# Storing the residual rows early and adding the scaled feed-forward output to them in DRAM with accumulating DMAs

A Trainium2 kernel in raw Bass, reviewed for correctness before it was run.

## The reference

~~~python
import numpy as np
import jax
import jax.numpy as jnp
def _softmax(x, axis=-1):
    return jax.nn.softmax(x, axis=axis)
def _gelu(x):
    return jax.nn.gelu(x, approximate=True)
def _silu(x):
    return jax.nn.silu(x)
def _sigmoid(x):
    return jax.nn.sigmoid(x)
def _layernorm(x, axis=-1, eps=1e-05):
    m = jnp.mean(x, axis=axis, keepdims=True)
    v = jnp.var(x, axis=axis, keepdims=True)
    return (x - m) / jnp.sqrt(v + eps)
def _scatter_add(tgt, idx, src, axis=0):
    return tgt.at[idx].add(src)
def _segment_sum(src, seg, n):
    return jax.ops.segment_sum(src, seg, n)
kernel_name = 'mk_gps_d1_gnn_r8_61579f'
def setup_inputs(seed: int=0):
    np.random.seed(seed)
    _w = jnp.asarray
    def _rec_inputs():
        import jax
        import jax.numpy as jnp
        _gk = jax.random.key(seed)
        x = -0.0003019 + 1 * jax.random.normal(jax.random.fold_in(_gk, 1), (1250, 1024), jnp.float32)
        src = jax.random.randint(jax.random.fold_in(_gk, 2), (40000,), 0, 1250, jnp.int32)
        dst = jax.random.randint(jax.random.fold_in(_gk, 3), (40000,), 0, 1250, jnp.int32)
        _o = jnp.argsort(dst, stable=True)
        src = src[_o]
        dst = dst[_o]
        return (x, src, dst)
    x, src, dst = _rec_inputs()
    def _L0_gnn_setup():
        import jax, jax.numpy as jnp
        import numpy as np
        N = 2500
        E = 40000
        IN = 1024
        HID = 256
        H = 4
        D = HID // H
        OUT = 1024
        EPS = 1e-06
        NEG_SLOPE = 0.2
        key = jax.random.key(seed)
        ks = jax.random.split(key, 8)
        x = jax.random.normal(ks[0], (N, IN), dtype=jnp.float32)
        edge_index = jax.random.randint(ks[1], (2, E), 0, N, dtype=jnp.int64)
        s = 0.02
        return {'x': x, 'edge_index': edge_index, 'rms_w': jnp.ones((IN,), dtype=jnp.float32), 'W_down': jax.random.normal(ks[2], (IN, HID), dtype=jnp.float32) * s, 'Wl': jax.random.normal(ks[3], (HID, HID), dtype=jnp.float32) * s, 'Wr': jax.random.normal(ks[4], (HID, HID), dtype=jnp.float32) * s, 'att': jax.random.normal(ks[5], (H, D), dtype=jnp.float32) * s, 'W_up': jax.random.normal(ks[6], (HID, OUT), dtype=jnp.float32) * s}
    _L0_gnn_all = _L0_gnn_setup()
    _L0_gnn_in = {k: v for k, v in _L0_gnn_all.items() if k in ('rms_w', 'W_down', 'Wl', 'Wr', 'att', 'W_up')}
    del _L0_gnn_all
    def _L0_mix_setup():
        import jax, jax.numpy as jnp
        import numpy as np
        EMBED_DIM = 1024
        NUM_HEADS = 16
        SCALE = (EMBED_DIM // NUM_HEADS) ** (-0.5)
        key = jax.random.key(seed)
        ks = jax.random.split(key, 9)
        B, S, E = (4, 256, EMBED_DIM)
        std = E ** (-0.5)
        x = jax.random.normal(ks[0], (B, S, E), dtype=jnp.float32)
        Wq = jax.random.normal(ks[1], (E, E), dtype=jnp.float32) * std
        bq = jax.random.normal(ks[2], (E,), dtype=jnp.float32) * 0.01
        Wk = jax.random.normal(ks[3], (E, E), dtype=jnp.float32) * std
        bk = jax.random.normal(ks[4], (E,), dtype=jnp.float32) * 0.01
        Wv = jax.random.normal(ks[5], (E, E), dtype=jnp.float32) * std
        bv = jax.random.normal(ks[6], (E,), dtype=jnp.float32) * 0.01
        Wo = jax.random.normal(ks[7], (E, E), dtype=jnp.float32) * std
        bo = jax.random.normal(ks[8], (E,), dtype=jnp.float32) * 0.01
        return {'x': x, 'Wq': Wq, 'bq': bq, 'Wk': Wk, 'bk': bk, 'Wv': Wv, 'bv': bv, 'Wo': Wo, 'bo': bo}
    _L0_mix_all = _L0_mix_setup()
    _L0_mix_in = {k: v for k, v in _L0_mix_all.items() if k in ('Wq', 'bq', 'Wk', 'bk', 'Wv', 'bv', 'Wo', 'bo')}
    del _L0_mix_all
    def _L0_ffn_setup():
        import jax, jax.numpy as jnp
        import numpy as np
        FP4_MAX = 6.0
        FP8_MAX = 448.0
        BLOCK = 16
        _FP4_VALS = jnp.array([0.0, 0.5, 1.0, 1.5, 2.0, 3.0, 4.0, 6.0], dtype=jnp.float32)
        _FP4_MIDS = jnp.array([0.25, 0.75, 1.25, 1.75, 2.5, 3.5, 5.0], dtype=jnp.float32)
        def fp4_global_scale(w):
            return FP8_MAX * FP4_MAX / jnp.max(jnp.abs(w))
        def fake_quant_nvfp4(x, global_scale):
            sh = x.shape
            xb = x.reshape(sh[:-1] + (sh[-1] // BLOCK, BLOCK))
            amax = jnp.max(jnp.abs(xb), axis=-1, keepdims=True)
            sc = jnp.clip(amax / FP4_MAX * global_scale, 0.0, FP8_MAX)
            sc8 = sc.astype(jnp.float8_e4m3fn).astype(jnp.float32)
            dq = sc8 / global_scale
            safe_dq = jnp.where(dq == 0.0, 1.0, dq)
            a = jnp.clip(jnp.abs(xb) / safe_dq, 0.0, FP4_MAX)
            q = jnp.sign(xb) * _FP4_VALS[jnp.digitize(a, _FP4_MIDS)]
            return (q * dq).reshape(sh)
        def nvfp4_linear(x, w, s_in):
            s_w = fp4_global_scale(w)
            xq = fake_quant_nvfp4(x, s_in)
            wq = fake_quant_nvfp4(w, s_w)
            return jnp.einsum('bsh,oh->bso', xq, wq)
        key = jax.random.key(seed)
        ks = jax.random.split(key, 6)
        B, S, H, I = (4, 256, 1024, 512)
        x = jax.random.normal(ks[0], (B, S, H), dtype=jnp.float32)
        gate_w = 0.05 * jax.random.normal(ks[1], (I, H), dtype=jnp.float32)
        up_w = 0.05 * jax.random.normal(ks[2], (I, H), dtype=jnp.float32)
        down_w = 0.05 * jax.random.normal(ks[3], (H, I), dtype=jnp.float32)
        s_in = (FP8_MAX * FP4_MAX / jnp.max(jnp.abs(jax.random.normal(ks[4], (1, H), dtype=jnp.float32)))).reshape(1)
        s_in_down = (FP8_MAX * FP4_MAX / jnp.max(jnp.abs(jax.random.normal(ks[5], (1, I), dtype=jnp.float32)))).reshape(1)
        return {'x': x, 'gate_w': gate_w, 'up_w': up_w, 'down_w': down_w, 's_in': s_in, 's_in_down': s_in_down}
    _L0_ffn_all = _L0_ffn_setup()
    _L0_ffn_in = {k: v for k, v in _L0_ffn_all.items() if k in ('gate_w', 'up_w', 'down_w', 's_in', 's_in_down')}
    del _L0_ffn_all
    return {'x': x, 'src': src, 'dst': dst, 'L0_gnn_rms_w': _L0_gnn_in['rms_w'], 'L0_gnn_W_down': _L0_gnn_in['W_down'], 'L0_gnn_Wl': _L0_gnn_in['Wl'], 'L0_gnn_Wr': _L0_gnn_in['Wr'], 'L0_gnn_att': _L0_gnn_in['att'], 'L0_gnn_W_up': _L0_gnn_in['W_up'], 'L0_mix_Wq': _L0_mix_in['Wq'], 'L0_mix_bq': _L0_mix_in['bq'], 'L0_mix_Wk': _L0_mix_in['Wk'], 'L0_mix_bk': _L0_mix_in['bk'], 'L0_mix_Wv': _L0_mix_in['Wv'], 'L0_mix_bv': _L0_mix_in['bv'], 'L0_mix_Wo': _L0_mix_in['Wo'], 'L0_mix_bo': _L0_mix_in['bo'], 'L0_ffn_gate_w': _L0_ffn_in['gate_w'], 'L0_ffn_up_w': _L0_ffn_in['up_w'], 'L0_ffn_down_w': _L0_ffn_in['down_w'], 'L0_ffn_s_in': _L0_ffn_in['s_in'], 'L0_ffn_s_in_down': _L0_ffn_in['s_in_down']}
def reference(x, src, dst, L0_gnn_rms_w, L0_gnn_W_down, L0_gnn_Wl, L0_gnn_Wr, L0_gnn_att, L0_gnn_W_up, L0_mix_Wq, L0_mix_bq, L0_mix_Wk, L0_mix_bk, L0_mix_Wv, L0_mix_bv, L0_mix_Wo, L0_mix_bo, L0_ffn_gate_w, L0_ffn_up_w, L0_ffn_down_w, L0_ffn_s_in, L0_ffn_s_in_down):
    import jax
    import jax.numpy as jnp
    def _L0_gnn_ref(x, edge_index, rms_w, W_down, Wl, Wr, att, W_up):
        import jax, jax.numpy as jnp
        import numpy as np
        N = 2500
        E = 40000
        IN = 1024
        HID = 256
        H = 4
        D = HID // H
        OUT = 1024
        EPS = 1e-06
        NEG_SLOPE = 0.2
        n = x.shape[0]
        ms = jnp.mean(jnp.square(x), axis=-1, keepdims=True)
        x = x * jax.lax.rsqrt(ms + EPS) * rms_w
        x = x @ W_down
        loop = jnp.arange(n, dtype=edge_index.dtype)
        src = jnp.concatenate([edge_index[0], loop])
        dst = jnp.concatenate([edge_index[1], loop])
        xl = (x @ Wl).reshape(n, H, D)
        xr = (x @ Wr).reshape(n, H, D)
        msg = xl[src] + xr[dst]
        act = jnp.where(msg > 0, msg, NEG_SLOPE * msg)
        e = jnp.einsum('ehd,hd->eh', act, att)
        m = jax.ops.segment_max(e, dst, num_segments=n)
        p = jnp.exp(e - m[dst])
        denom = jax.ops.segment_sum(p, dst, num_segments=n)
        alpha = p / (denom[dst] + 1e-16)
        out = jax.ops.segment_sum(alpha[..., None] * xl[src], dst, num_segments=n)
        out = out.reshape(n, HID)
        return out @ W_up
    def _L0_mix_ref(x, Wq, bq, Wk, bk, Wv, bv, Wo, bo):
        import jax, jax.numpy as jnp
        import numpy as np
        EMBED_DIM = 1024
        NUM_HEADS = 16
        SCALE = (EMBED_DIM // NUM_HEADS) ** (-0.5)
        q = jnp.einsum('bse,fe->bsf', x, Wq) + bq
        k = jnp.einsum('bse,fe->bsf', x, Wk) + bk
        v = jnp.einsum('bse,fe->bsf', x, Wv) + bv
        scores = jnp.einsum('bse,bte->bst', q, k) * SCALE
        out = jnp.einsum('bst,bte->bse', scores, v)
        return jnp.einsum('bse,fe->bsf', out, Wo) + bo
    def _L0_ffn_ref(x, gate_w, up_w, down_w, s_in, s_in_down):
        import jax, jax.numpy as jnp
        import numpy as np
        FP4_MAX = 6.0
        FP8_MAX = 448.0
        BLOCK = 16
        _FP4_VALS = jnp.array([0.0, 0.5, 1.0, 1.5, 2.0, 3.0, 4.0, 6.0], dtype=jnp.float32)
        _FP4_MIDS = jnp.array([0.25, 0.75, 1.25, 1.75, 2.5, 3.5, 5.0], dtype=jnp.float32)
        def fp4_global_scale(w):
            return FP8_MAX * FP4_MAX / jnp.max(jnp.abs(w))
        def fake_quant_nvfp4(x, global_scale):
            sh = x.shape
            xb = x.reshape(sh[:-1] + (sh[-1] // BLOCK, BLOCK))
            amax = jnp.max(jnp.abs(xb), axis=-1, keepdims=True)
            sc = jnp.clip(amax / FP4_MAX * global_scale, 0.0, FP8_MAX)
            sc8 = sc.astype(jnp.float8_e4m3fn).astype(jnp.float32)
            dq = sc8 / global_scale
            safe_dq = jnp.where(dq == 0.0, 1.0, dq)
            a = jnp.clip(jnp.abs(xb) / safe_dq, 0.0, FP4_MAX)
            q = jnp.sign(xb) * _FP4_VALS[jnp.digitize(a, _FP4_MIDS)]
            return (q * dq).reshape(sh)
        def nvfp4_linear(x, w, s_in):
            s_w = fp4_global_scale(w)
            xq = fake_quant_nvfp4(x, s_in)
            wq = fake_quant_nvfp4(w, s_w)
            return jnp.einsum('bsh,oh->bso', xq, wq)
        gate_out = nvfp4_linear(x, gate_w, s_in[0])
        up_out = nvfp4_linear(x, up_w, s_in[0])
        hidden = jax.nn.silu(gate_out) * up_out
        return nvfp4_linear(hidden, down_w, s_in_down[0])
    edge_index = jnp.stack([src, dst])
    xn = _layernorm(x, axis=-1)
    x = x + _L0_gnn_ref(xn, edge_index, L0_gnn_rms_w, L0_gnn_W_down, L0_gnn_Wl, L0_gnn_Wr, L0_gnn_att, L0_gnn_W_up) + _L0_mix_ref(xn[None], L0_mix_Wq, L0_mix_bq, L0_mix_Wk, L0_mix_bk, L0_mix_Wv, L0_mix_bv, L0_mix_Wo, L0_mix_bo)[0]
    x = x + _L0_ffn_ref(_layernorm(x, axis=-1)[None], L0_ffn_gate_w, L0_ffn_up_w, L0_ffn_down_w, L0_ffn_s_in, L0_ffn_s_in_down)[0]
    return x
_drawn_inputs = setup_inputs
def setup_inputs(seed=0):
    import zlib
    import numpy as np
    out = dict(_drawn_inputs(seed))
    spreads = {'L0_gnn_rms_w': (1.0, 0.6)}
    factors = {'L0_gnn_W_down': 8.0,
     'L0_gnn_Wl': 8.0,
     'L0_gnn_Wr': 8.0,
     'L0_gnn_att': 8.0,
     'L0_gnn_W_up': 8.0,
     'L0_mix_bq': 7.938,
     'L0_mix_bk': 8.0,
     'L0_mix_bv': 7.927,
     'L0_mix_bo': 8.0,
     'L0_ffn_gate_w': 8.0,
     'L0_ffn_up_w': 8.0,
     'L0_ffn_down_w': 8.0}
    for name, (base, spread) in spreads.items():
        noise = np.random.default_rng([zlib.crc32(name.encode()), seed]).standard_normal(out[name].shape)
        drawn = base * np.exp(spread * noise) if base else spread * noise
        out[name] = jnp.asarray(drawn.astype(out[name].dtype))
    for name, factor in factors.items():
        out[name] = (out[name] * factor).astype(out[name].dtype)
    return out
~~~

## The kernel before

This version passed the check below.

Parts that the change does not touch are left out, as marked.

~~~python
import math
from contextlib import ExitStack
import concourse.bass as bass
from concourse import mybir
ALU = mybir.AluOpType
ACT = mybir.ActivationFunctionType
AX = mybir.AxisListType
F32 = mybir.dt.float32
BF16 = mybir.dt.bfloat16
I32 = mybir.dt.int32
U8 = mybir.dt.uint8
P = 128
N = 1250
E = 40000
D = 1024
HID = 256
H = 4
DH = HID // H
MR = DH + 1
HR = DH + 2
SLOPE = 0.2
ROW = H * HR
I = 512
C = 10
EARLY = 6
NC = 128
NP = NC * C
LAST_ROWS = N - NC * (C - 1)
EP = 125
KB = D // P
R = 6
CAPS = (54, 41, 38, 36, 34, 33, 32, 30, 28, 26)
SLOTS = max(CAPS)
HALF_ROUND = (H // 2) * MR * (R + 1)
DEG_MAX, KEY_STEP = 1023.0, 2048.0
PAD = 64
DG_HI, DG_LO = 40, 32
TC = E // EP
PIECES = 4
TP = TC // PIECES
FAR = 1.0e30
NOBODY = NP - 1
LN_EPS = 1e-5
RMS_EPS = 1e-6
FP4_MAX, FP8_MAX = 6.0, 448.0
QB = 16
SCALE = (D // 16) ** -0.5
EXPONENT = 0x7F800000
HALF_BIT = 0x00400000
UP = 2.0 ** 22
TIE_UP = 1.0 + 2.0 ** -22
HALF = 512
NH2 = NP // 5
PRODUCTS_AT, GROUP_STEP = 192.0, {"p0c": 2.0}
ROUND_0_AT, ROUND_STEP = 232.0, 8.0
P0_AT, P0_TURNED_AT = 8, 11
LOW, HIGH = range(4), range(4, 8)
GRAM = [(m, 1) for m in (4, 0, 5, 1, 6, 2, 7, 3)] + [(m, 0) for m in (0, 4, 1, 5, 2, 6, 3, 7)]
FROM_HIGH = [(h, m) for h in range(2) for m in (*HIGH, *LOW)]
FROM_LOW = [(0, m) for m in LOW] + [(1, m) for m in LOW] + [(0, m) for m in HIGH] + [(1, m) for m in HIGH]
ORDER = {"p": FROM_HIGH, "kv": FROM_LOW, "t1": FROM_LOW,
         "t2": [(4 * h + m, n) for n in range(2) for h in range(2) for m in range(4)],
         "base": [(c, h) for c in range(EARLY) for h in range(2)]}
TURNED_AFTER = {("lin", 0): (1,), ("gram", 2): (2,), ("gram", 3): (3,), ("gram", 5): (4,), ("gram", 6): (5,), ("gram", 7): (6,),
                ("gram", 10): (7,), ("gram", 14): (8,), ("p", 1): (9,), ("p", 2): (10,), ("p", 3): (11,)}
def rows(c):
    return NC if c < C - 1 else LAST_ROWS
def rounds():
# ... lines 69 to 74 left out
ROUNDS = rounds()
LAST = len(ROUNDS) - 1
LAST_OF = [g for g, (_, _, _, _, last) in enumerate(ROUNDS) if last]
GATHERED = [sum(ROUNDS[i][2] for i in range(g % 4, g + 1, 4)) for g in range(LAST + 1)]
# ... lines 79 to 92 left out
def gps_layer(nc, x, src, dst, rms_w, w_down, wl, wr, att, w_up, wq, bq, wk_t, bk, wv_t, bv,
# ... lines 94 to 101 left out
    with ExitStack() as ctx:
        def sb(name, shape, dt=F32):
            return ctx.enter_context(nc.sbuf_tensor(name, shape, dt))
        def ps(name, shape, dt=F32):
            return ctx.enter_context(nc.psum_tensor(name, shape, dt))
        def sem(name):
            return ctx.enter_context(nc.semaphore(name))
        msg_table = nc.dram_tensor("msg_table", (NP, ROW), F32, kind="Internal").ap()
        src_table = nc.dram_tensor("src_table", (1, E + PAD), I32, kind="Internal").ap()
        csr_dram = nc.dram_tensor("csr_dram", (3, DG_HI * DG_LO), F32, kind="Internal").ap()
        perm_dram = nc.dram_tensor("perm_dram", (NP, 3), F32, kind="Internal").ap()
        xr_table = nc.dram_tensor("xr_table", (NP, H * MR), F32, kind="Internal").ap()
        gnn_dram = nc.dram_tensor("gnn_dram", (NP, HID), F32, kind="Internal").ap()
        gu_dram = nc.dram_tensor("gu_dram", (P, KB, D), BF16, kind="Internal").ap()
        dn_dram = nc.dram_tensor("dn_dram", (P, 4, D), BF16, kind="Internal").ap()
# ... lines 117 to 168 left out
        gs = sb("gs", [P, 3])
        cscale = sb("cscale", [P, 3])
        tot = sb("tot", [DG_HI, 1])
        top_first = sb("top_first", [NC, C, H])
# ... lines 173 to 179 left out
        turned = ps("turned", [P, 4 * HALF])
        tp = turned[:, 0:2 * HALF].rearrange("p (a n) -> p a n", a=2)
        tpb = turned[:, 2 * HALF:].bitcast(BF16).rearrange("p (a n) -> p a n", a=2)
        receiver = turned[0:NC, 0:H * MR].rearrange("p (h d) -> p h d", d=MR)
        m4 = turned[0:NC, 4 * HALF - R * H * MR:].rearrange("p (j h d) -> p j h d", j=R, d=MR)
        x_in = [sem(f"x_in{c}") for c in range(C)]
        wd_in, rms_in, wlr_in = sem("wd_in"), sem("rms_in"), sem("wlr_in")
        edges_in = sem("edges_in")
        consts_in = sem("consts_in")
        src_copied = sem("src_copied")
        csr_out, csr_in = sem("csr_out"), sem("csr_in")
        rank_done, perm_out, perm_in = sem("rank_done"), sem("perm_out"), sem("perm_in")
        xr_out, xr_in = sem("xr_out"), sem("xr_in")
        gnn_out_sem, gnn_in = sem("gnn_out"), [sem("gnn_in0"), sem("gnn_in1")]
        w_in = [sem("w_in0"), sem("w_in1")]
        table_out = sem("table_out")
        vb_in = sem("vb_in")
        bo_in = sem("bo_in")
        tail_w_in = sem("tail_w_in")
        wt_out = [sem("wt_out0"), sem("wt_out1")]
        stored = sem("stored")
        neigh_in = sem("neigh_in")
        xg_in = [sem(f"xg_in{i}") for i in range(4)]
        pool_const = sem("pool_const")
        pool_step = sem("pool_step")
        dve_step = sem("dve_step")
        stats_done = sem("stats_done")
        rstd_done = sem("rstd_done")
        xhat_done = sem("xhat_done")
        wd_scaled, watt_done = sem("wd_scaled"), sem("watt_done")
        xt_tp, xt_taken = sem("xt_tp"), sem("xt_taken")
        digits_done, hist_read = sem("digits_done"), sem("hist_read")
        tot_done, off_done, csr_done = sem("tot_done"), sem("off_done"), sem("csr_done")
        flag_in, flag_all = sem("flag_in"), sem("flag_all")
        order_done, over_done = sem("order_done"), sem("over_done")
        sort_const, sort_count, sort_sum, sort_row, sort_part, sort_place, sort_src, sort_pick, sort_put, sorted_src = (
            sem(f"sort_{k}") for k in ("const", "count", "sum", "row", "part", "place", "src", "pick", "put", "done"))
        sort_dve, over_tick = sem("sort_dve"), sem("over_tick")
        over_edge, over_near, over_idx, over_xg, over_z, over_e, over_dve = (
            sem(f"over_{k}") for k in ("edge", "near", "idx", "xg", "z", "e", "dve"))
# ... lines 220 to 229 left out
        gnn_norm = sem("gnn_norm")
        gt_tp, gt_taken = sem("gt_tp"), sem("gt_taken")
        ln2_done = sem("ln2_done")
        act_step = sem("act_step")
        x2_full, x2_taken = sem("x2_full"), sem("x2_taken")
        stats2_done, rstd2_done = sem("stats2_done"), sem("rstd2_done")
        q_done, q_tp, q_taken = sem("q_done"), sem("q_tp"), sem("q_taken")
        gu_full, silu_done, hid_done = sem("gu_full"), sem("silu_done"), sem("hid_done")
        h_done, h_tp, h_taken = sem("h_done"), sem("h_tp"), sem("h_taken")
        down_full, y_done = sem("down_full"), sem("y_done")
        base = xhat
        bias_bc = base[:, C - 1, :]
        tail_mem = round_mem
        silu = [tail_mem[0:NC, i * I:(i + 1) * I] for i in range(2)]
        ln2 = [tail_mem[0:NC, (1 + i) * D:(2 + i) * D] for i in range(2)]
        qa = tail_mem[0:NC, 3 * D:4 * D]
        x_last = tail_mem[0:LAST_ROWS, 3 * D:4 * D]
        hidden = tail_mem[0:NC, 4 * D:4 * D + I]
        q_bf = [tail_mem[0:NC, (9 + i) * I:(10 + i) * I].bitcast(BF16) for i in range(2)]
        q_t = [tail_mem[:, (11 + i) * I:(12 + i) * I].bitcast(BF16).rearrange("p (k n) -> p k n", k=KB) for i in range(2)]
        h_bf = [tail_mem[0:NC, 13 * I + i * 256:13 * I + (i + 1) * 256].bitcast(BF16) for i in range(2)]
        h_t = [tail_mem[:, 14 * I + i * 256:14 * I + (i + 1) * 256].bitcast(BF16).rearrange("p (k n) -> p k n", k=4)
               for i in range(2)]
        base_at = [xhat_t[:, :, c * NC:(c + 1) * NC] for c in range(C)]
        gnn_tr = xr_sb[:, :, :].rearrange("p c f -> p (c f)")[:, 0:2 * NP].rearrange("p (k n) -> p k n", k=2)
        NB = (D + I) // QB
        blocks_of = tail_mem[0:NC, 15 * I:15 * I + 8 * NB].rearrange("p (a b) -> p a b", a=8)
        squares = tail_mem[0:NC, 15 * I + 8 * NB:16 * I + 8 * NB].bitcast(BF16)
        tail_max, tail_g = blocks_of[:, 0], blocks_of[:, 1]
        tail_factors = [(blocks_of[:, 4 + 2 * i], blocks_of[:, 5 + 2 * i]) for i in range(2)]
        gnn_out = [xr_sb[:, c, 0:HID] for c in range(C)]
        running = [acc_sb[:, c, 0:H * MR] for c in range(C)]
        gnn_nat = [acc_sb[:, c, 0:HID] for c in range(C)]
        wgu_sb = wslot[1][:, :].bitcast(BF16).rearrange("p (k d) -> p k d", k=KB)
        wdn_sb = wslot[0][:, 0:4 * I].bitcast(BF16).rearrange("p (k d) -> p k d", k=4)
        wup_sb = wslot[0][:, 4 * I:4 * I + 2 * D].rearrange("p (k d) -> p k d", k=2)
        behind = (R + 1) * ROW
        wt = xg_mem[:, behind:behind + D]
        wq_bf = [xg_mem[:, behind + D + i * I:behind + D + (i + 1) * I].bitcast(BF16) for i in range(2)]
        wt_stage = [prod_mem[:, i * I:(i + 1) * I].bitcast(BF16) for i in range(2)]
        blk_max = [xg_mem[:, behind + 2 * D:behind + 2 * D + 256], blk_max_1]
        qs = m_mem[:, 2688:2688 + 6 * 64].rearrange("p (a b) -> p a b", a=6)
        w_factors = (qs[:, 2], qs[:, 3])
        row_junk = m_mem[:, 0:NP // 4].bitcast(BF16)
        dst_i = m_mem[0:EP, 320:320 + TC].bitcast(I32)
        digit = m_mem[0:EP, 640:640 + 2 * TC].bitcast(I32).rearrange("p (a t) -> p a t", a=2)
        digit_f = xg_mem[0:EP, 4160:4160 + TC].bitcast(BF16).rearrange("p (a t) -> p a t", a=2)
        iota_i = m_mem[0:NC, 1280:1280 + 64].bitcast(I32)
        iota_f = m_mem[0:NC, 1344:1344 + 64]
        iota_b = m_mem[0:NC, 1408:1408 + 32].bitcast(BF16)
        hist = m_mem[0:DG_HI, 1440:1472]
        hist_inc = m_mem[0:DG_HI, 1472:1504]
# ... lines 282 to 341 left out
        def _(sp):
# ... lines 343 to 366 left out
            for q in range(12):
# ... lines 368 to 378 left out
                if q == 2:
                    sp.wait_ge(acc_taken["act"], taken[index_of["lin", 0]])
                    sp.dma_start(xr_table.rearrange("(c p) f -> p c f", p=NC), xr_sb[:]).then_inc(xr_out, 16)
                    sp.dma_start(msg_table.rearrange("(c p) f -> p c f", p=NC), acc_sb[:]).then_inc(table_out, 16)
                if q == 3:
                    sp.wait_ge(perm_out, 16 * C)
# ... lines 385 to 400 left out
                if q < 8:
                    sp.dma_start(gu_dram[:, :, q * P:(q + 1) * P], st.rearrange("p (k o) -> p k o", k=KB)).then_inc(wt_out[q % 2], 16)
                else:
                    d = q - 8
                    sp.dma_start(dn_dram[:, :, d * 2 * P:(d + 1) * 2 * P],
# ... lines 406 to 408 left out
                sp.dma_start(view(n), uses[n][1]).then_inc(w_in[n % 2], 16)
                if n == 8:
                    sp.wait_ge(acc_taken["dve"], taken[index_of["kv", 15]])
                    sp.dma_start(bias_bc, bo.rearrange("(a d) -> a d", a=1).to_broadcast([P, D])).then_inc(bo_in, 16)
            sp.wait_ge(acc_full, read_by[10])
            sp.wait_ge(wt_out[0], 16 * 6)
            sp.wait_ge(wt_out[1], 16 * 6)
            sp.dma_start(wdn_sb, dn_dram).then_inc(tail_w_in, 16)
            sp.dma_start(wgu_sb, gu_dram).then_inc(tail_w_in, 16)
            sp.dma_start(wup_sb, w_up.rearrange("(k p) d -> p k d", p=P)).then_inc(tail_w_in, 16)
            sp.wait_ge(acc_full, index_of["bias", 1] + 1)
            for c in range(C - 1):
                sp.dma_start(base[:, c, :], x[c * NC:(c + 1) * NC, :]).then_inc(x_in[c], 16)
            sp.wait_ge(mul_done, LAST + 1)
            sp.dma_start(x_last, x[(C - 1) * NC:N, :]).then_inc(x_in[C - 1], 16)
            sp.wait_ge(gnn_out_sem, 16 * C)
            for i, cs in enumerate((slice(0, 2), slice(2, C))):
                sp.dma_start(acc_sb[:, cs, 0:HID], gnn_dram.rearrange("(c p) f -> p c f", p=NC)[:, cs, :]).then_inc(gnn_in[i], 16)
            for c in range(C):
                sp.wait_ge(y_done, c + 1)
                n = rows(c)
                sp.dma_start(out[c * NC:c * NC + n, :], base[0:n, c, :]).then_inc(stored, 16)
            sp.wait_ge(stored, 16 * C)
        @block.gpsimd
        def _(pool):
            steps = [0]
            def step(ins):
                steps[0] += 1
                ins.then_inc(pool_step, 1)
                pool.wait_ge(pool_step, steps[0])
            def gather(g):
                c, j0, n, _, _ = ROUNDS[g]
                if g >= 4:
                    pool.wait_ge(mul_done, g - 3)
                for j in range(n):
                    if j == 4 and g >= 3:
                        rescale(g - 3)
                    pool.indirect_dma_start(xg[g % 4][:, j, :], None, msg_table,
                                            bass.IndirectOffsetOnAxis(idx[:, c, j0 + j:j0 + j + 1], 0)).then_inc(xg_in[g % 4], 16)
            def largest_weight(n):
# ... lines 449 to 451 left out
            step(nc.gpsimd.affine_select(out=ident[:], in_=ident[:], compare_op=ALU.not_equal, fill=1.0,
                                         base=0, pattern=[[-1, P]], channel_multiplier=1))
            nc.gpsimd.tensor_copy(identb[:], ident[:]).then_inc(pool_const, 1)
            step(nc.gpsimd.memset(tri[:], 1.0))
            nc.gpsimd.affine_select(out=tri[:], in_=tri[:], compare_op=ALU.is_gt, fill=0.0, base=0,
                                    pattern=[[1, DG_HI]], channel_multiplier=-1).then_inc(pool_const, 1)
            nc.gpsimd.iota(iota_i, pattern=[[1, 64]], base=0, channel_multiplier=0).then_inc(pool_const, 1)
            nc.gpsimd.iota(node_i, pattern=[[NC, C]], base=0, channel_multiplier=1).then_inc(pool_const, 1)
            nc.gpsimd.memset(eps_col[:], LN_EPS)
            nc.gpsimd.memset(minus_half[:], -0.5).then_inc(pool_const, 1)
            nc.gpsimd.memset(ones32, 1.0).then_inc(pool_const, 1)
            nc.gpsimd.memset(xhat[:, C - 1, :], 0.0).then_inc(pool_const, 1)
            nc.gpsimd.memset(acc_sb[:], 1.0).then_inc(pool_const, 1)
            nc.gpsimd.iota(key_node_i, pattern=[[1, DG_LO]], base=0, channel_multiplier=DG_LO).then_inc(pool_const, 1)
            step(nc.gpsimd.memset(far_col[:], 0.0))
            nc.gpsimd.affine_select(out=far_col[:], in_=far_col[:], compare_op=ALU.is_gt, fill=FAR, base=LAST_ROWS,
                                    pattern=[[0, 1]], channel_multiplier=-1).then_inc(pool_const, 1)
            nc.gpsimd.memset(tick[:], 1.0).then_inc(over_tick, 1)
# ... lines 470 to 492 left out
            with pool.If(unordered > 0):
                pool.wait_ge(sort_count, 1)
                nc.gpsimd.iota(is_node.bitcast(I32), pattern=[[1, N]], base=0, channel_multiplier=0).then_inc(sort_const, 1)
                nc.gpsimd.memset(before, 1.0).then_inc(sort_const, 1)
                pool.wait_ge(sort_const, 2)
# ... lines 498 to 547 left out
                if g >= 1:
                    pool.wait_ge(sum_done, g)
                pool.wait_ge(e_done, g + 1)
                nc.gpsimd.tensor_tensor(halves_of[g % 3][:, :, :, n].rearrange("p i (h d) -> p i h d", d=MR),
                                        running[c].rearrange("p (i h d) -> p i h d", i=2, d=MR),
                                        pz[:, g % 2, n, :].rearrange("p (i h) -> p i h", i=2).unsqueeze(3).to_broadcast([NC, 2, H // 2, MR]),
                                        ALU.mult).then_inc(rescaled, 1)
            pool.wait_ge(wq_tp, 12)
            pool.wait_ge(colsum_done, 1)
            for g in range(1, LAST + 1):
                gather(g)
                if g - 5 in LAST_OF:
                    send_attention(LAST_OF.index(g - 5))
            for g in range(LAST - 2, LAST + 1):
                rescale(g)
            for c in range(C):
                if LAST_OF[c] + 5 > LAST:
                    send_attention(c)
            for c in range(C):
                pool.wait_ge(stats2_done, c + 1)
                nc.gpsimd.tensor_tensor(rstd[:, c:c + 1], small[:, c:c + 1], minus_half[:, 0:1], ALU.pow).then_inc(rstd2_done, 1)
        @block.tensor
        def _(pe):
            done = [0]
            def group(kind, i, products, behind=None):
                n = index_of[kind, i]
                assert n == done[0]
                done[0] += 1
                if n >= 4:
                    pe.wait_ge(acc_taken[groups[n - 4][2]], taken[n - 4])
                for nth, (o, a, b, first, last) in enumerate(products):
                    if behind and nth == behind[0]:
                        pe.wait_ge(behind[1], behind[2])
                    if first is None:
                        mm = nc.tensor.transpose(o(acc[:, n % 4, :]), a, b)
                    else:
                        mm = nc.tensor.matmul(o(acc[:, n % 4, :]), a, b, start=first, stop=last)
                mm.then_inc(acc_full, 1)
            def count_receivers(q):
                pe.wait_ge(digits_done, q + 1)
# ... lines 588 to 593 left out
            for c in range(C):
                pe.wait_ge(xhat_done, c + 1)
                for h in range(2):
# ... lines 597 to 599 left out
                    for k in range(4):
                        kk = 4 * h + k
                        mm = nc.tensor.transpose(tp[:, h, k * NC:(k + 1) * NC], xhat[:, c, kk * P:(kk + 1) * P],
                                                 ident[0:NC, 0:NC])
                    mm.then_inc(xt_tp, 1)
# ... lines 605 to 623 left out
            for c in range(C):
                if c == 2:
                    pe.wait_ge(tot_done, 1)
                    pe.wait_ge(pool_const, 10)
                    nc.tensor.matmul(tp[0:DG_HI, 1, 0:1], tri, tot[:], start=True, stop=True).then_inc(off_done, 1)
                    turn_weights(0, 1)
                pe.wait_ge(acc_taken["act"], taken[index_of["hid", 2 * (c // 2) + 1]])
# ... lines 631 to 639 left out
            def sum_places():
                pe.wait_ge(order_done, 1)
                unordered = pe.value_load(flags_i[0:1, 0:1], min_val=0, max_val=1)
                with pe.If(unordered > 0):
# ... lines 644 to 648 left out
                    pe.wait_ge(sort_part, 1)
                    nc.tensor.matmul(tp[0:EP, 0, 0:N - 2 * HALF], before, place_of[:, 2 * HALF:N], start=True, stop=True).then_inc(sort_sum, 1)
                    pe.wait_ge(sort_part, 2)
            turn_due("lin", 0)
# ... lines 653 to 696 left out
            for i in range(16):
                if i in (0, 8):
                    pe.wait_ge(acc_taken["dve"], taken[index_of["p", 7 if i == 0 else 15]])
                mul("kv", i, 5, mat_b)
            for i in range(16):
                if i in (0, 8):
                    pe.wait_ge(acc_taken["dve"], taken[index_of["kv", 11 if i == 0 else 15]])
                mul("t1", i, 7, mat_a)
            for i in range(16):
                if i in (0, 8):
                    pe.wait_ge(acc_taken["act"], taken[index_of["t1", 11 if i == 0 else 15]])
                halves_in("t2", i, 9)
                to, nb = ORDER["t2"][i]
# ... lines 710 to 720 left out
            def x2(c):
# ... lines 722 to 724 left out
                elif c >= 2:
                    pe.wait_ge(x2_taken, c - 1 if c <= 4 else c)
                pe.wait_ge(gt_taken, c + 1)
                for h in range(2):
# ... lines 729 to 737 left out
            def turn_attention(c):
                if c >= 2:
                    pe.wait_ge(gt_taken, c - 1)
                pe.wait_ge(gnn_in[0 if c < 2 else 1], 16)
                for k in range(2):
                    mm = nc.tensor.transpose(tp[:, c % 2, k * NC:(k + 1) * NC], gnn_nat[c][:, k * P:(k + 1) * P], ident[0:NC, 0:NC])
                mm.then_inc(gt_tp, 1)
            def turn_q(c):
                pe.wait_ge(q_done, c + 1)
# ... lines 747 to 751 left out
            def gate_up(c):
# ... lines 753 to 755 left out
                else:
                    pe.wait_ge(x2_taken, 4)
                for h in range(2):
                    for k in range(KB):
# ... lines 760 to 762 left out
            def down(c):
# ... lines 764 to 770 left out
                if c >= 1:
                    pe.wait_ge(y_done, c)
                else:
                    pe.wait_ge(gt_taken, C)
                for h in range(2):
                    for k in range(4):
                        mm = nc.tensor.matmul(tp[0:NC, h, :], h_t[c % 2][:, k, 0:NC], wdn_sb[:, k, h * HALF:(h + 1) * HALF],
                                              start=(k == 0), stop=(k == 3))
                mm.then_inc(down_full, 1)
            for c in range(C):
                turn_attention(c)
# ... lines 782 to 811 left out
        def _(act):
# ... lines 813 to 824 left out
            def take_attention(c):
                act.wait_ge(gt_tp, c + 1)
                nc.scalar.copy(gnn_tr[:, :, c * NC:(c + 1) * NC],
                               tp[:, c % 2, 0:2 * NC].rearrange("p (k n) -> p k n", k=2)).then_inc(gt_taken, 1)
            def piece(q):
                act.wait_ge(wq_tp, q + 1)
# ... lines 831 to 837 left out
            def take(n):
# ... lines 839 to 845 left out
                elif kind == "lr":
# ... lines 847 to 851 left out
                    nc.scalar.activation(xr_sb[:, i, :].rearrange("p (h d) -> p h d", d=MR)[:, :, 1:MR],
                                         a[0:NC, HID:2 * HID].rearrange("p (h d) -> p h d", d=DH), ACT.Copy,
                                         scale=rrms[:, i:i + 1]).then_inc(t, 1)
                elif kind == "lin":
                    for c in range(C):
# ... lines 857 to 870 left out
                elif kind == "base":
                    c, h = ORDER["base"][i]
                    act.wait_ge(acc_full, index_of["base", ORDER["base"].index((c, 1))] + 1)
                    nc.scalar.copy(base_at[c][:, 4 * h:4 * h + 4, :], a.rearrange("p (k n) -> p k n", k=4)).then_inc(t, 1)
                elif kind == "t2":
                    to, nb = ORDER["t2"][i]
                    nc.scalar.activation(mat_a[:, to, nb * HALF:(nb + 1) * HALF], a, ACT.Copy, scale=SCALE).then_inc(t, 1)
            for c in range(C):
                for h in range(2):
                    act.wait_ge(xt_tp, 2 * c + h + 1)
                    nc.scalar.copy(xhat_t[:, 4 * h:4 * h + 4, c * NC:(c + 1) * NC],
                                   tp[:, h, 0:4 * NC].rearrange("p (k n) -> p k n", k=4)).then_inc(xt_taken, 1)
                if c % 2:
                    if c == 1:
                        act.wait_ge(rms_in, 16)
                        act.wait_ge(wd_in, 16)
                        for k in range(KB):
                            nc.scalar.activation(wd_sb[:, k, :], wd_sb[:, k, :], ACT.Copy, scale=rms_col[:, k:k + 1]).then_inc(wd_scaled, 1)
                    take(index_of["hid", c - 1])
                    take(index_of["hid", c])
# ... lines 891 to 912 left out
            with act.If(rounds_over > 0):
                with act.Fori(0, rounds_over) as r:
                    for c in range(C):
                        act.wait_ge(over_z, r * C + (c + 1))
                        nc.scalar.activation(pz[:, 0], z[:, 0], ACT.Exp, scale=-1.0).then_inc(over_e, 1)
                act.wait_ge(over_done, 1)
            for g, (c, _, slots, first, _) in enumerate(ROUNDS):
# ... lines 920 to 922 left out
                for h in range(H):
                    ins = nc.scalar.activation(pz[:, g % 2, 0:slots + 1, h], z[:, g % 3, 0:slots + 1, h], ACT.Exp, scale=-1.0,
                                               bias=z[:, (g + 1) % 3, top_slot(g + 1), h:h + 1])
                ins.then_inc(e_done, 1)
                act.wait_ge(e_done, g + 1)
                for h in range(H):
                    if h == H // 2:
                        if g >= 1:
                            act.wait_ge(sum_done, g)
                        else:
                            act.wait_ge(wt_out[0], 16 * 6)
                            act.wait_ge(wt_out[1], 16 * 6)
                    to = halves_of[g % 3][:, h // 2, (h % 2) * MR:(h % 2 + 1) * MR, :]
                    for j in range(slots):
                        ins = nc.scalar.activation(to[:, :, j], xg[g % 4][:, j, h * HR + 1:(h + 1) * HR], ACT.Copy, scale=pz[:, g % 2, j, h:h + 1])
                ins.then_inc(mul_done, 1)
            for n in due("act", None):
                take(n)
            def deviation(c):
                act.wait_ge(x2_taken, c + 1)
                step(nc.scalar.activation(mean_var[:, c, 0:1], less_mean[:, c:c + 1], ACT.Copy, scale=-1.0 / D))
                step(nc.scalar.activation(squares, base[:, c, :], ACT.Square, bias=mean_var[:, c, 0:1],
                                          accum_out=mean_var[:, c, 1:2]))
                nc.scalar.activation(small[:, c:c + 1], mean_var[:, c, 1:2], ACT.Identity, scale=1.0 / D,
                                     bias=eps_col[:, 0:1]).then_inc(stats2_done, 1)
            def turn_over(c):
                act.wait_ge(q_tp, c + 1)
                if c >= 2:
                    act.wait_ge(gu_full, c - 1)
                nc.scalar.copy(q_t[c % 2][:, :, 0:NC], tpb[:, 0, :].rearrange("p (k n) -> p k n", k=KB)[:, :, 0:NC]).then_inc(q_taken, 1)
            for c in range(4):
                take_attention(c)
            deviation(0)
            take_attention(4)
            take_attention(5)
            normalize(0)
            deviation(1)
            take_attention(6)
            take_attention(7)
            normalize(1)
            take_attention(8)
            take_attention(9)
            deviation(2)
            deviation(3)
            for k in range(-1, C + 2):
                if 0 <= k + 1 < C:
                    turn_over(k + 1)
                if 2 <= k + 2 < C:
                    normalize(k + 2)
                c = k - 2
                if 0 <= c < C:
                    act.wait_ge(h_tp, c + 1)
                    if c >= 2:
                        act.wait_ge(down_full, c - 1)
                    nc.scalar.copy(h_t[c % 2][:, :, 0:NC], tpb[:, 1, 0:4 * P].rearrange("p (k n) -> p k n", k=4)[:, :, 0:NC]).then_inc(h_taken, 1)
                c = k + 1
                if 0 <= c < C:
                    act.wait_ge(gu_full, c + 1)
                    if c >= 2:
                        act.wait_ge(hid_done, c - 1)
                    nc.scalar.activation(silu[c % 2], acc[0:NC, 2, :], ACT.Silu, scale=cscale[0:NC, 0:1]).then_inc(silu_done, 1)
                if 4 <= k + 4 < C:
                    deviation(k + 4)
        @block.vector
        def _(dve):
            steps = [0]
            def step(ins):
                steps[0] += 1
                ins.then_inc(dve_step, 1)
                dve.wait_ge(dve_step, steps[0])
            def scales(amax, g, factors, temps):
                sc8, inv = factors
                e, magic = temps
                if g.shape[1] == 1:
                    step(nc.vector.tensor_scalar(sc8, amax, 1.0 / FP4_MAX, g, ALU.mult, ALU.mult))
                else:
                    step(nc.vector.scalar_tensor_tensor(sc8, amax, 1.0 / FP4_MAX, g, ALU.mult, ALU.mult))
                step(nc.vector.tensor_scalar(sc8, sc8, FP8_MAX, 0.0, ALU.min, ALU.max))
                step(nc.vector.tensor_scalar(e.bitcast(I32), sc8.bitcast(I32), EXPONENT, None, ALU.bitwise_and))
                step(nc.vector.tensor_scalar(magic, e, 2.0 ** -6, 1.5 * 2.0 ** 20, ALU.max, ALU.mult))
# ... lines 1003 to 1086 left out
            def weight_end(n):
                dve.wait_ge(wq_done, 4 * n + 4)
                s = s_in_bc[:, 0:1] if n < 2 else s_in_bc[:, 1:2]
                step(nc.vector.tensor_scalar(cscale[:, n:n + 1], gs[:, n:n + 1], s, None, ALU.mult))
                nc.vector.reciprocal(cscale[:, n:n + 1], cscale[:, n:n + 1]).then_inc(w_quantized, 1)
            dve.wait_ge(consts_in, 80)
            dve.wait_ge(wlr_in, 32)
# ... lines 1094 to 1251 left out
            with dve.If(rounds_over > 0):
                seq = [0]
                def link(ins, r):
                    seq[0] += 1
                    ins.then_inc(over_dve, 1)
                    dve.wait_ge(over_dve, seq[0] if r is None else r * LINKS + (3 + seq[0]))
                LINKS = 16 * C
                dve.wait_ge(xr_in, 16 * C)
# ... lines 1260 to 1298 left out
            def tail_scales(k):
# ... lines 1300 to 1303 left out
                if k - 1 >= 0:
                    c = k - 1
                    dve.wait_ge(silu_done, c + 1)
                    nc.vector.scalar_tensor_tensor(hidden, acc[0:NC, 3, :], cscale[0:NC, 1:2], silu[c % 2], ALU.mult, ALU.mult).then_inc(hid_done, 1)
                    dve.wait_ge(hid_done, c + 1)
                    ins = block_max(tail_max[:, D // QB:], hidden)
# ... lines 1310 to 1328 left out
            def add_up(c):
                n = rows(c)
                dve.wait_ge(x_in[c], 32)
                last = nc.vector.tensor_tensor(base[0:n, c, :], x_last if c == C - 1 else base[:, c, :], bias_bc[0:n, :], ALU.add)
                if c < EARLY:
                    step(last)
                    dve.wait_ge(acc_taken["act"], taken[index_of["base", ORDER["base"].index((c, 1))]])
                    b = base[:, c, :].rearrange("p (k n) -> p k n", k=KB)
                    last = nc.vector.tensor_tensor(b, base_at[c], b, ALU.add)
                step(last)
            def residual(c):
                dve.wait_ge(x2_full, c + 1)
                b = x2_bank(c)
                both = base[:, c, :].rearrange("p (a b) -> p a b", a=2)
                nc.vector.scalar_tensor_tensor(both, acc[0:NC, b:b + 2, :], 1.0, both, ALU.mult, ALU.add,
                                               accum_out=less_mean[:, c:c + 1]).then_inc(x2_taken, 1)
            def finish(c):
                dve.wait_ge(down_full, c + 1)
                nc.vector.scalar_tensor_tensor(base[:, c, :].rearrange("p (a b) -> p a b", a=2), tp[0:NC, 0:2, :],
                                               cscale[0:NC, 2:3], base[:, c, :].rearrange("p (a b) -> p a b", a=2),
                                               ALU.mult, ALU.add).then_inc(y_done, 1)
            dve.wait_ge(xr_in, 16 * C)
            step(add_receiver(0))
# ... lines 1352 to 1368 left out
                if g >= 1:
                    close(g - 1)
            close(LAST)
            for n in due("dve", None):
                take(n)
            dve.wait_ge(acc_taken["dve"], count["dve"])
            for c in (*range(EARLY - 2), *range(EARLY, C - 1), *range(max(0, EARLY - 2), min(EARLY, C - 1)), C - 1):
                add_up(c)
            residual(0)
            residual(1)
            for k in range(-1, C + 3):
                if k <= C:
                    tail_scales(k)
                if 0 <= k + 1 < C:
                    rows_rounded(k + 1)
                for c in (2, 3) if k == -1 else (k + 4,):
                    if c < C:
                        residual(c)
                if 0 <= k - 3 < C:
                    finish(k - 3)
                if 0 <= k - 1 < C:
                    hidden_rounded(k - 1)
def kernel(x, src, dst, L0_gnn_rms_w, L0_gnn_W_down, L0_gnn_Wl, L0_gnn_Wr, L0_gnn_att, L0_gnn_W_up, L0_mix_Wq,
           L0_mix_bq, L0_mix_Wk, L0_mix_bk, L0_mix_Wv, L0_mix_bv, L0_mix_Wo, L0_mix_bo, L0_ffn_gate_w, L0_ffn_up_w,
           L0_ffn_down_w, L0_ffn_s_in, L0_ffn_s_in_down):
    import numpy as np
    import concourse.bacc as bacc
    from concourse.bass_utils import run_bass_kernel_spmd
    given = dict(x=x, src=src, dst=dst, rms_w=L0_gnn_rms_w, w_down=L0_gnn_W_down, wl=L0_gnn_Wl, wr=L0_gnn_Wr,
                 att=L0_gnn_att, w_up=L0_gnn_W_up, wq=L0_mix_Wq, bq=L0_mix_bq, wk_t=np.asarray(L0_mix_Wk).T,
                 bk=L0_mix_bk, wv_t=np.asarray(L0_mix_Wv).T, bv=L0_mix_bv, wo_t=np.asarray(L0_mix_Wo).T, bo=L0_mix_bo,
                 gate_w=L0_ffn_gate_w, up_w=L0_ffn_up_w, down_w=L0_ffn_down_w, s_in=L0_ffn_s_in,
                 s_in_down=L0_ffn_s_in_down)
    nc = bacc.Bacc("TRN2", target_bir_lowering=False, num_devices=1)
    arrays, args = {}, {}
    for name, a in given.items():
        a = np.ascontiguousarray(a)
        arrays[f"in_{name}"] = a
        args[name] = nc.dram_tensor(f"in_{name}", a.shape, mybir.dt.from_np(a.dtype), kind="ExternalInput").ap()
    args["out"] = nc.dram_tensor("out_x", (N, D), F32, kind="ExternalOutput").ap()
# ... lines 1409 to 1412 left out
~~~

## The change

The last feed-forward step is taken off the vector engine for nine of the ten row chunks. The sync engine stores the residual stream to `out` as soon as `residual(c)` has produced it. The scalar engine scales the down projection out of PSUM into one of two `y_scaled` buffers laid over the spent `acc_sb`, and GpSimd adds each buffer onto the stored rows with an accumulating DMA. The short last chunk keeps the old path through `finish`.

~~~diff
--- before.py
+++ after.py
@@ -197,8 +197,9 @@
         bo_in = sem("bo_in")
         tail_w_in = sem("tail_w_in")
         wt_out = [sem("wt_out0"), sem("wt_out1")]
         stored = sem("stored")
+        x2_stored = [sem(f"x2_stored{c}") for c in range(C - 1)]
         neigh_in = sem("neigh_in")
         xg_in = [sem(f"xg_in{i}") for i in range(4)]
         pool_const = sem("pool_const")
         pool_step = sem("pool_step")
@@ -259,8 +260,9 @@
         tail_factors = [(blocks_of[:, 4 + 2 * i], blocks_of[:, 5 + 2 * i]) for i in range(2)]
         gnn_out = [xr_sb[:, c, 0:HID] for c in range(C)]
         running = [acc_sb[:, c, 0:H * MR] for c in range(C)]
         gnn_nat = [acc_sb[:, c, 0:HID] for c in range(C)]
+        y_scaled = [acc_sb[:, :, :].rearrange("p c f -> p (c f)")[:, i * D:(i + 1) * D] for i in range(2)]
         wgu_sb = wslot[1][:, :].bitcast(BF16).rearrange("p (k d) -> p k d", k=KB)
         wdn_sb = wslot[0][:, 0:4 * I].bitcast(BF16).rearrange("p (k d) -> p k d", k=4)
         wup_sb = wslot[0][:, 4 * I:4 * I + 2 * D].rearrange("p (k d) -> p k d", k=2)
         behind = (R + 1) * ROW
@@ -423,12 +425,13 @@
             sp.dma_start(x_last, x[(C - 1) * NC:N, :]).then_inc(x_in[C - 1], 16)
             sp.wait_ge(gnn_out_sem, 16 * C)
             for i, cs in enumerate((slice(0, 2), slice(2, C))):
                 sp.dma_start(acc_sb[:, cs, 0:HID], gnn_dram.rearrange("(c p) f -> p c f", p=NC)[:, cs, :]).then_inc(gnn_in[i], 16)
-            for c in range(C):
-                sp.wait_ge(y_done, c + 1)
-                n = rows(c)
-                sp.dma_start(out[c * NC:c * NC + n, :], base[0:n, c, :]).then_inc(stored, 16)
+            for c in range(C - 1):
+                sp.wait_ge(x2_taken, c + 1)
+                sp.dma_start(out[c * NC:(c + 1) * NC, :], base[:, c, :]).then_inc(x2_stored[c], 16)
+            sp.wait_ge(y_done, C)
+            sp.dma_start(out[(C - 1) * NC:N, :], base[0:LAST_ROWS, C - 1, :]).then_inc(stored, 16)
             sp.wait_ge(stored, 16 * C)
         @block.gpsimd
         def _(pool):
             steps = [0]
@@ -562,11 +565,19 @@
                 rescale(g)
             for c in range(C):
                 if LAST_OF[c] + 5 > LAST:
                     send_attention(c)
+            def add_to_stored(c):
+                pool.wait_ge(y_done, c + 1)
+                pool.wait_ge(x2_stored[c], 16)
+                pool.dma_start(out[c * NC:(c + 1) * NC, :], y_scaled[c % 2], accum_op=ALU.add).then_inc(stored, 16)
             for c in range(C):
                 pool.wait_ge(stats2_done, c + 1)
                 nc.gpsimd.tensor_tensor(rstd[:, c:c + 1], small[:, c:c + 1], minus_half[:, 0:1], ALU.pow).then_inc(rstd2_done, 1)
+                if c >= 7:
+                    add_to_stored(c - 7)
+            for c in range(3, C - 1):
+                add_to_stored(c)
         @block.tensor
         def _(pe):
             done = [0]
             def group(kind, i, products, behind=None):
@@ -944,8 +955,16 @@
                 step(nc.scalar.activation(squares, base[:, c, :], ACT.Square, bias=mean_var[:, c, 0:1],
                                           accum_out=mean_var[:, c, 1:2]))
                 nc.scalar.activation(small[:, c:c + 1], mean_var[:, c, 1:2], ACT.Identity, scale=1.0 / D,
                                      bias=eps_col[:, 0:1]).then_inc(stats2_done, 1)
+            def scale_down(c):
+                act.wait_ge(down_full, c + 1)
+                if c >= 2:
+                    act.wait_ge(stored, 16 * (c - 1))
+                else:
+                    act.wait_ge(gt_tp, C)
+                nc.scalar.activation(y_scaled[c % 2].rearrange("p (a b) -> p a b", a=2), tp[0:NC, 0:2, :], ACT.Copy,
+                                     scale=cscale[0:NC, 2:3]).then_inc(y_done, 1)
             def turn_over(c):
                 act.wait_ge(q_tp, c + 1)
                 if c >= 2:
                     act.wait_ge(gu_full, c - 1)
@@ -980,8 +999,10 @@
                     act.wait_ge(gu_full, c + 1)
                     if c >= 2:
                         act.wait_ge(hid_done, c - 1)
                     nc.scalar.activation(silu[c % 2], acc[0:NC, 2, :], ACT.Silu, scale=cscale[0:NC, 0:1]).then_inc(silu_done, 1)
+                if 0 <= k - 2 < C - 1:
+                    scale_down(k - 2)
                 if 4 <= k + 4 < C:
                     deviation(k + 4)
         @block.vector
         def _(dve):
@@ -1383,9 +1404,9 @@
                     rows_rounded(k + 1)
                 for c in (2, 3) if k == -1 else (k + 4,):
                     if c < C:
                         residual(c)
-                if 0 <= k - 3 < C:
+                if k - 3 == C - 1:
                     finish(k - 3)
                 if 0 <= k - 1 < C:
                     hidden_rounded(k - 1)
 def kernel(x, src, dst, L0_gnn_rms_w, L0_gnn_W_down, L0_gnn_Wl, L0_gnn_Wr, L0_gnn_att, L0_gnn_W_up, L0_mix_Wq,
~~~

## The check

The check is the build for the chip, then a run in the instruction-level simulator with its race detector on. The run must end, and the outputs must be finite and agree with the reference within bounds. The ways it can end:

A. it passes
B. a data race: two accesses to the same memory (SBUF, PSUM or DRAM) that nothing orders, a PSUM bank conflict among them
C. a semaphore race: a wait that different increments can meet, or an increment or clear that is not ordered with a wait and can change what the wait sees
D. deadlock or hang: instructions wait on each other for ever, whether the build finds the cycle, the simulator stops, or the run times out
E. NaN or inf turns up in an output or on the way
F. wrong values: finite, but they differ from the reference by more than the check allows
G. a read of memory that was never written or still holds another tile's data, or an access out of bounds
H. the build refuses the kernel: no space, an operand or instruction that the hardware rules do not allow, or a check of the builder such as low-precision accumulation
I. the chip stops the program with an error

## The review, before the run

**DRAM rows of `out`.** The plain store of chunk c increments its own `x2_stored[c]`. `add_to_stored` waits `pool.wait_ge(x2_stored[c], 16)` before accumulating. Chunks are disjoint, and chunk 9 is written once by SP after `y_done` reaches 10. Safe. An fp32 accumulate belongs on the GpSimd queue, which is where it is issued.

**`base[:, c, :]`.** SP reads it after `x2_taken >= c + 1`, and `residual` runs in chunk order. The old in-place writer `finish(c)` now runs only for chunk 9, which SP does not store early. Safe.

**`y_scaled` over `acc_sb`.** Two buffers of 1024 words fit in 10 × 264 = 2640. The earlier readers of `gnn_nat` are the PE transposes, and `act.wait_ge(gt_tp, C)` covers all ten. PE itself waited on both `gnn_in` semaphores. First use is safe.

**PSUM banks of `tp`.** ACT reads after `down_full >= c + 1`. `down(c)` waits `y_done >= c` before it overwrites. `finish(9)` needs `down(9)`, which needs `y_done` 9, so the increments from the two engines are ordered. Safe.

**Waits that left DVE.** `finish(k - 3)` also held back `hidden_rounded(k - 1)`, which reuses `h_bf[(k - 1) % 2]` after PE has transposed it. That function's own wait is not shown. The neighbouring code waits explicitly for each reuse, so a small doubt remains.

**Progress.** `scale_down(2)` at k = 4 needs add 0. Pool issues add 0 after `stats2_done` 8, which ACT gives at k = 3. `scale_down(3)` needs add 1, released by `deviation(8)` at k = 4. `scale_down(4)` needs add 2, released by `deviation(9)` at k = 5. The old DVE order already forced `down(k - 3)` ahead of `gate_up(k + 1)` on PE. No cycle found.

**Totals.** Nine adds and one store give 160 on `stored`, and SP waits for 160.

**Reuse of `y_scaled[c % 2]`: the least trusted place.** `scale_down(c)` waits `act.wait_ge(stored, 16 * (c - 1))`, meaning "adds 0 to c-2 are finished". Every add increments the same `stored`, and `add_to_stored` never waits for the previous add.

- c = 2 (threshold 16): add 1 is issued only after `deviation(8)`, which ACT runs after this wait. Safe by program order.
- c = 3 (threshold 32): add 2 comes after `deviation(9)`, which also follows the wait. Safe.
- c = 4 (threshold 48): add 3 comes from the loop `for c in range(3, C - 1)`. It needs only `y_done >= 4` and `x2_stored[3]`. At k = 5 ACT runs `scale_down(3)` and then `deviation(9)`. Pool is therefore released to issue add 2 and add 3 back to back.

From 32, the wait for 48 can be met by some increments of add 2 and some of add 3. Add 2 may still be reading `y_scaled[0]` when ACT writes chunk 4 there. The same holds for c = 5 to 8.

The Trainium skill's DMA page (DMA: Bandwidth & Descriptors) states that a DMA's 16 increments come from engines finishing independently. It adds that two DMAs in flight on one semaphore can satisfy a wait meant for the first, and it asks for one semaphore per in-flight slot. The existing code keeps to this with `xg_in[g % 4]`, `w_in[n % 2]`, `wt_out[q % 2]` and one `x_in` per chunk. In the code shown, this is the only partial-count wait on a semaphore shared by overlapping DMAs. Two `stored` semaphores indexed by `c % 2` would close it.

**Numerics and build.** The fp32 rounding is harmless. Nine more semaphores look affordable. `ACT.Copy` with a per-partition scale is used elsewhere. `cscale[:, 2:3]` is written long before by DVE.

Chances: A 16%, B 9%, C 64%, D 3%, E 1%, F 2%, G 1%, H 3%, I 1%.

Forecast: C

## The result

The version failed with a semaphore race.

~~~text
SemaphoreRace: Activation (I-6825) waits for semaphore $134 stored >= 48, which can be met by Pool (I-2124) (incremented it to 48) and also by Pool (I-2127) (incremented it to 64): on hardware the wait may pass after either.
~~~

## The repair

A later version passed the same check. Against the failing version:

~~~diff
--- before.py
+++ after.py
@@ -192,18 +192,19 @@
         xr_out, xr_in = sem("xr_out"), sem("xr_in")
         gnn_out_sem, gnn_in = sem("gnn_out"), [sem("gnn_in0"), sem("gnn_in1")]
         w_in = [sem("w_in0"), sem("w_in1")]
         table_out = sem("table_out")
         vb_in = sem("vb_in")
         bo_in = sem("bo_in")
         tail_w_in = sem("tail_w_in")
         wt_out = [sem("wt_out0"), sem("wt_out1")]
         stored = sem("stored")
+        added = [sem("added0"), sem("added1")]
         x2_stored = [sem(f"x2_stored{c}") for c in range(C - 1)]
         neigh_in = sem("neigh_in")
         xg_in = [sem(f"xg_in{i}") for i in range(4)]
         pool_const = sem("pool_const")
         pool_step = sem("pool_step")
         dve_step = sem("dve_step")
         stats_done = sem("stats_done")
         rstd_done = sem("rstd_done")
         xhat_done = sem("xhat_done")
@@ -425,19 +426,21 @@
             sp.dma_start(x_last, x[(C - 1) * NC:N, :]).then_inc(x_in[C - 1], 16)
             sp.wait_ge(gnn_out_sem, 16 * C)
             for i, cs in enumerate((slice(0, 2), slice(2, C))):
                 sp.dma_start(acc_sb[:, cs, 0:HID], gnn_dram.rearrange("(c p) f -> p c f", p=NC)[:, cs, :]).then_inc(gnn_in[i], 16)
             for c in range(C - 1):
                 sp.wait_ge(x2_taken, c + 1)
                 sp.dma_start(out[c * NC:(c + 1) * NC, :], base[:, c, :]).then_inc(x2_stored[c], 16)
             sp.wait_ge(y_done, C)
             sp.dma_start(out[(C - 1) * NC:N, :], base[0:LAST_ROWS, C - 1, :]).then_inc(stored, 16)
-            sp.wait_ge(stored, 16 * C)
+            sp.wait_ge(stored, 16)
+            sp.wait_ge(added[0], 16 * 5)
+            sp.wait_ge(added[1], 16 * 4)
         @block.gpsimd
         def _(pool):
             steps = [0]
             def step(ins):
                 steps[0] += 1
                 ins.then_inc(pool_step, 1)
                 pool.wait_ge(pool_step, steps[0])
             def gather(g):
                 c, j0, n, _, _ = ROUNDS[g]
@@ -563,19 +566,19 @@
                     send_attention(LAST_OF.index(g - 5))
             for g in range(LAST - 2, LAST + 1):
                 rescale(g)
             for c in range(C):
                 if LAST_OF[c] + 5 > LAST:
                     send_attention(c)
             def add_to_stored(c):
                 pool.wait_ge(y_done, c + 1)
                 pool.wait_ge(x2_stored[c], 16)
-                pool.dma_start(out[c * NC:(c + 1) * NC, :], y_scaled[c % 2], accum_op=ALU.add).then_inc(stored, 16)
+                pool.dma_start(out[c * NC:(c + 1) * NC, :], y_scaled[c % 2], accum_op=ALU.add).then_inc(added[c % 2], 16)
             for c in range(C):
                 pool.wait_ge(stats2_done, c + 1)
                 nc.gpsimd.tensor_tensor(rstd[:, c:c + 1], small[:, c:c + 1], minus_half[:, 0:1], ALU.pow).then_inc(rstd2_done, 1)
                 if c >= 7:
                     add_to_stored(c - 7)
             for c in range(3, C - 1):
                 add_to_stored(c)
         @block.tensor
         def _(pe):
@@ -953,19 +956,19 @@
                 act.wait_ge(x2_taken, c + 1)
                 step(nc.scalar.activation(mean_var[:, c, 0:1], less_mean[:, c:c + 1], ACT.Copy, scale=-1.0 / D))
                 step(nc.scalar.activation(squares, base[:, c, :], ACT.Square, bias=mean_var[:, c, 0:1],
                                           accum_out=mean_var[:, c, 1:2]))
                 nc.scalar.activation(small[:, c:c + 1], mean_var[:, c, 1:2], ACT.Identity, scale=1.0 / D,
                                      bias=eps_col[:, 0:1]).then_inc(stats2_done, 1)
             def scale_down(c):
                 act.wait_ge(down_full, c + 1)
                 if c >= 2:
-                    act.wait_ge(stored, 16 * (c - 1))
+                    act.wait_ge(added[c % 2], 16 * (c // 2))
                 else:
                     act.wait_ge(gt_tp, C)
                 nc.scalar.activation(y_scaled[c % 2].rearrange("p (a b) -> p a b", a=2), tp[0:NC, 0:2, :], ACT.Copy,
                                      scale=cscale[0:NC, 2:3]).then_inc(y_done, 1)
             def turn_over(c):
                 act.wait_ge(q_tp, c + 1)
                 if c >= 2:
                     act.wait_ge(gu_full, c - 1)
                 nc.scalar.copy(q_t[c % 2][:, :, 0:NC], tpb[:, 0, :].rearrange("p (k n) -> p k n", k=KB)[:, :, 0:NC]).then_inc(q_taken, 1)
~~~

## Which parts matter

Each of these was run through the same check:

- only the part of the repair at lines 201 to 201 (from `x2_stored = [sem(f"x2_stored{c}") for c in range(C - 1)]`) of the failing version: failed with a semaphore race, as before
- the repair without its part at lines 434 to 434 (from `sp.wait_ge(stored, 16 * C)`) of the failing version: deadlocked ("DeadlockException: Deadlock detected! / simulate(): machine quiescent with 5 timeline(s) still parked — deadlock: /   core 0 I-10026: parked on SemWait { wait: SyncWait { sync_type: semaphore, id: 134, ant_name: Some("stored"), wait_mode: sem_ge_imm, wait_value: Some(160), wait_reg: None }, receive_overhead_ns: 0 }")
- the repair without its part at lines 572 to 572 (from `pool.dma_start(out[c * NC:(c + 1) * NC, :], y_scaled[c % 2], accum_op=`) of the failing version: deadlocked ("DeadlockException: Deadlock detected! / simulate(): machine quiescent with 21 timeline(s) still parked — deadlock: /   core 0 I-179: parked on SemWait { wait: SyncWait { sync_type: semaphore, id: 227, ant_name: Some("y_done"), wait_mode: sem_ge_imm, wait_value: Some(10), wait_reg: None }, receive_overhead_ns: 0 }")
- the repair without its part at lines 962 to 962 (from `act.wait_ge(stored, 16 * (c - 1))`) of the failing version: deadlocked ("DeadlockException: Deadlock detected! / simulate(): machine quiescent with 21 timeline(s) still parked — deadlock: /   core 0 I-179: parked on SemWait { wait: SyncWait { sync_type: semaphore, id: 227, ant_name: Some("y_done"), wait_mode: sem_ge_imm, wait_value: Some(10), wait_reg: None }, receive_overhead_ns: 0 }")

## Why

**The fault.** Every accumulating DMA signals one semaphore: `y_scaled[c % 2], accum_op=ALU.add).then_inc(stored, 16)`. The scalar engine uses a partial count of it to decide that a buffer is free: `act.wait_ge(stored, 16 * (c - 1))`. That threshold is meant to say "adds 0 to c-2 are finished". It says so only if add c-1 cannot start before the wait passes, or starts only after adds 0 to c-2 are finished. `add_to_stored` waits for `y_done` and `x2_stored[c]`, and has no wait of its own for the previous add.

**The arithmetic of the message.** Nothing but the adds raises `stored` to 48 or 64, since SP's store to it comes after `sp.wait_ge(y_done, C)`. The adds are issued in order 0, 1, 2, ..., so the increment to 48 is add 2 and the increment to 64 is add 3. A threshold of 48 is `16 * (4 - 1)`, so the waiter is `scale_down(4)`.

- c = 2, threshold 16: add 1 follows `stats2_done` 9. ACT gives that in `deviation(8)`, at k = 4 and after this wait. Only add 0 can count.
- c = 3, threshold 32: add 2 follows `deviation(9)`, which ACT runs at k = 5 after this wait. Only adds 0 and 1 can count.
- c = 4, threshold 48: add 3 comes from `for c in range(3, C - 1)` and needs only `y_done >= 4` and `x2_stored[3]`. `scale_down(3)` has already raised `y_done` to 4. Adds 2 and 3 can both be in flight, and increments of either can lift the count from 32 to 48. Add 4 needs `y_done >= 5`, which `scale_down(4)` itself gives, so no third DMA takes part. The message names exactly two.

By the same reading the waits for c = 5 to 8 are open too. The run stopped at the first, so those are not shown.

**The repair.** `.then_inc(added[c % 2], 16)` gives each buffer its own semaphore, and `act.wait_ge(added[c % 2], 16 * (c // 2))` waits for every earlier add from that buffer. For c = 4 the threshold is 32, from adds 0 and 2. The next add on `added[0]` is add 4, which waits for `scale_down(4)`. No later DMA can contribute, so the wait now proves that add 2 has finished. This is a real ordering of the buffer's reader against its next writer, not a silencing of the check.

**What the part runs decide.** The declaration alone left the race as it was. The other three parts must go together:

- Increment left on `stored`: ACT reaches `scale_down(2)` and waits for `added[0]` to reach 16, and nothing increments it. Further on, SP is parked on `y_done` 10, as printed.
- ACT wait left on `stored`: `scale_down(2)` waits for `stored` to reach 16. The only remaining increment is SP's last store, placed after `sp.wait_ge(y_done, C)`. `y_done` cannot reach 10 without `scale_down(2)`, so the two wait on each other.
- SP's final wait left at `16 * C`: `stored` now receives 16 in all, and SP parks on 160, as printed.

The final wait did not cause the race. In the failing version 160 was the sum of all increments. It changes only because the nine adds moved: 16 for the store, `16 * 5` for the even chunks and `16 * 4` for the odd ones.

The separate `x2_stored` semaphores, the layout of `y_scaled` and the `gt_tp` wait have nothing to do with the fault. They are unchanged in the version that passed.

**Not settled.** No run shows wrong numbers from the race, or how close adds 2 and 3 come in time.

## On a chip

It can do harm: the Trainium skill's page "DMA: Bandwidth & Descriptors" says that the 16 increments come from engines finishing independently, and that two DMAs in flight on one semaphore can satisfy a wait meant for the first. ACT could then overwrite `y_scaled[0]` while add 2 still reads it, and rows of chunk 2 in `out` could come out wrong. How often the timing would allow it is not run.

## The review in hindsight

The review named the fault, the letter and the trip. The step that decided it was to ask, for each threshold, whether the next add could be issued before the wait. It closed c = 2 and c = 3 by ACT's program order (`deviation(8)` and `deviation(9)` come after the waits). It then saw that add 3 "needs only `y_done >= 4` and `x2_stored[3]`", which lifts that protection at c = 4.

"From 32, the wait for 48 can be met by some increments of add 2 and some of add 3" points at the same wait and the same two DMAs as the tool's message. The proposed cure, two semaphores indexed by `c % 2`, is the form of the repair. Its progress argument found no cycle, and the repaired version, which keeps the same order of adds and scales, ran to the end.

The check of totals (nine adds and one store give 160) was rightly kept apart from the partial counts. The final wait on the full sum was unambiguous, while the intermediate wait for 48 was not.

## What to carry to other kernels

When several DMAs signal one semaphore and some engine waits for a partial count, ask for each threshold whether the next DMA on that semaphore can be issued before the wait passes, without its issuer having waited for the DMAs counted; if it can, the count does not say which DMA finished. Check every trip, because the first trips may be ordered by accident and a later loop may drop that order. Give each buffer slot its own semaphore and ask the same question of each wait on it, and when an increment moves, move every wait on it, the final one included: each repair run that left one of them behind deadlocked.
